# A change to a kernel

A Trainium2 kernel in raw Bass. Each change is traced through the code before it is run; then its result is given, and at the end why.

## The inputs

From the reference program:

~~~python
kernel_name = 'mk_gps_d1_gnn_r32_877eb1'
~~~

The reference program's inputs, by name, type and shape:

~~~text
x: float32 [625, 768]
src: int32 [10625]
dst: int32 [10625]
L0_gnn_W1s: float32 [768, 768]
L0_gnn_b1s: float32 [768]
L0_gnn_W1d: float32 [768, 768]
L0_gnn_b1d: float32 [768]
L0_gnn_attn1: float32 [8, 96]
L0_gnn_ln1_w: float32 [768]
L0_gnn_ln1_b: float32 [768]
L0_gnn_Wos: float32 [768, 768]
L0_gnn_bos: float32 [768]
L0_gnn_Wod: float32 [768, 768]
L0_gnn_bod: float32 [768]
L0_gnn_attno: float32 [1, 768]
L0_gnn_lno_w: float32 [768]
L0_gnn_lno_b: float32 [768]
L0_mix_qkv_w: float32 [2304, 768]
L0_mix_qkv_b: float32 [2304]
L0_mix_proj_w: float32 [768, 768]
L0_mix_proj_b: float32 [768]
L0_mix_proj_mat: float32 [256, 64]
L0_ffn_gate_weight: float32 [8, 768]
L0_ffn_gate_bias: float32 [8]
L0_ffn_w1: float32 [8, 512, 768]
L0_ffn_w2: float32 [8, 768, 512]
L0_ffn_w3: float32 [8, 512, 768]
L0_ffn_sw1: float32 [512, 768]
L0_ffn_sw2: float32 [768, 512]
L0_ffn_sw3: float32 [512, 768]
~~~

## The kernel

This version passes the check below. Parts that the changes do not touch are left out, as marked.

~~~python
from contextlib import ExitStack
import concourse.bass as bass
from concourse import mybir
ACT = mybir.ActivationFunctionType
ALU = mybir.AluOpType
AX = mybir.AxisListType
F32 = mybir.dt.float32
F32R = mybir.dt.float32r
F16 = mybir.dt.float16
I32 = mybir.dt.int32
N = 625
P = 125
T = N // P
# ... lines 14 to 16 left out
TP = 626
# ... lines 18 to 26 left out
EXPERTS = 9
ROUTED = EXPERTS - 1
CAP = 256
BL = CAP // 128
JOBS_MIN = -(-2 * N // CAP) // 2 * 2
JOBS = -(-((2 * N + ROUTED * (CAP - 1)) // CAP) // 2) * 2
NB = (JOBS + 1) * BL
INTER = 512
IC = INTER // 128
# ... lines 36 to 38 left out
PIECE = 1536
def build(nc, x, src, dst, W1s, b1s, W1d, b1d, attn1, ln1_w, ln1_b, Wos, bos, Wod, bod, attno, lno_w,
          lno_b, qkv_wT, qk_bcols, v_brow, proj_wT, proj_b, proj_matT, gate_wT, gate_bias, moe_w, out):
    ctx = ExitStack()
    with ctx:
        def sem(name):
            return ctx.enter_context(nc.semaphore(name))
        def sb(name, shape, dt, stack=ctx):
            return stack.enter_context(nc.sbuf_tensor(name, shape, dt))
        def zone(tensors):
            with ExitStack() as here:
                return [sb(name, shape, dt, here) for name, shape, dt in tensors]
        def dram(name, shape, dt=F32):
            return nc.dram_tensor(name, shape, dt, kind="Internal").ap()
        WL = [DX, D + 1]
        table_src = [dram(f"table_src{l}", (N, WL[l])) for l in range(2)]
# ... lines 55 to 61 stand in the diff
        iota_i = sb("iota_i", [128, TP], I32)
        iota_h = sb("iota_h", [128, TP], F16)
        src_i = sb("src_i", [P, ET], I32)
        dst_i = sb("dst_i", [P, ET], I32)
# ... lines 66 to 68 left out
        idx_all = sb("idx_all", [P, ET, 3], I32)
        idx_cur = sb("idx_cur", [P, G, 3], I32)
# ... lines 71 to 82 left out
        cw = sb("cw", [P, T, EXPERTS], F32)
# ... lines 84 to 87 left out
        gate_g = sb("gate_g", [P, T, 4], F32)
        gate_b = sb("gate_b", [P, 8], F32)
        gate_w_raw = sb("gate_w_raw", [128, KC, 8], F32)
# ... lines 91 to 112 stand in the diff
        lst = sb("lst", [128, NB, 4], I32)
        gather_i = sb("gather_i", [128, BL], I32)
        scatter_i = sb("scatter_i", [128, BL], I32)
        counts, rows = zone([("counts", [P, T, N], F32), ("rows", [P, 4, D], F32)])
        (hid,) = zone([("hid", [128, 2, IC, TP], F32R)])
        hid_s, raw4, raw5, y_1 = zone([("hid_s", [128, 2, IC, CAP], F32R), ("raw4", [128, PIECE], F32),
# ... lines 119 to 124 stand in the diff
        xt_v = xt[:, 0:KC * N].rearrange("p (k n) -> p k n", k=KC)
        x2 = xt[0:P, :].rearrange("p (t d) -> p t d", t=T)
        (at,) = zone([("at", [128, 2, KC, TP], F32R)])
        mix_qt, mix_kt, mix_v, mix_kp, mix_kv = zone([
            ("mix_qt", [128, 2, N], F32), ("mix_kt", [128, 2, N], F32), ("mix_v", [P, 2, T, 2, MD + 1], F32),
            ("mix_kp", [P, 2, T, MF], F32), ("mix_kv", [128, 2, 2, MD + 1], F32)])
        dl1 = zone([("dl_a", [P, N * 8], F32), ("dl_b", [P, N * 8], F32), ("de_a", [P, 8, N], F32),
                    ("de_b", [P, 8, N], F32), ("under_raw", [P, 2 * KC * TP - 5000 + 1], F32), ("dpt", [P, 4 * N], F32)])
        atg0, atg1, y_0 = zone([("atg0", [128, 2, KC, CAP], F32R), ("atg1", [128, 2, KC, CAP], F32R), ("y_0", [128, D], F32)])
        atg, y_sb = [atg0, atg1], [y_0, y_1]
        sb("zone_a", [128, 2 * KC * TP], F32)
        wp0, wp1, wraw0, wraw1, fd_stage = zone([
            ("wp0", [128, 2, KC, HALF], F32R), ("wp1", [128, 2, KC, HALF], F32R),
            ("wraw0", [128, KC, HALF], F32), ("wraw1", [128, KC, HALF], F32), ("fd_stage", [P, T, DX], F32)])
        ring_s, ring_d, hot_s, hot_d = zone([
            ("ring_s", [P, G, DX], F32), ("ring_d", [P, G, DX], F32),
            ("hot_s", [P, G, TP], F16), ("hot_d", [P, G, TP], F16)])
        _, mix_w, pmt, v_row, mix_out, mix_qp = zone([
            ("under_ring", [P, 2 * G * DX], F32), ("mix_w", [128, 2, KC, 3 * 128], F32),
            ("pmt", [128, MF], F32), ("v_row", [1, D], F32), ("mix_out", [P, T, MH, MD + 1], F32),
            ("mix_qp", [128, 2, 2, N], F32)])
        _, wraw9, wp8, wp9 = zone([
# ... lines 147 to 149 left out
        _, neg, elu_o_t, elu_m_t = zone([
            ("under_neg", [P, 6 * KC * HALF + T * DX], F32), ("neg", [P, N], F32),
            ("elu_o", [P, D], F32), ("elu_m", [P, D], F32)])
        dl2, dpt2, elu_o2, elu_m2 = zone([
            ("dl2", [P, T, N], F32), ("dpt2", [P, 4 * N], F32), ("elu_o2", [P, D], F32), ("elu_m2", [P, D], F32)])
        _, gnn, _, xf = zone([
            ("under_gnn", [P, 2 * G * DX], F32), ("gnn", [P, T, D], F32),
            ("under_xf", [P, 6 * 6 * INTER - 2 * G * DX - 2 * T * D], F32), ("xf", [P, T, D], F32)])
        (we,) = zone([("we", [128, 6, 6 * INTER], F32R)])
        _, eraw, silu = zone([("under_we", [128, 6 * 6 * INTER], F32), ("eraw", [128, 3, PIECE], F32),
# ... lines 160 to 164 left out
        ps = ctx.enter_context(nc.psum_tensor("ps", [128, 8, 512], F32))
# ... lines 166 to 170 left out
        ln_var, ln_std, ln_done = sem("ln_var"), sem("ln_std"), sem("ln_done")
# ... lines 172 to 179 left out
        gathered = [[sem(f"gathered{l}_{j}") for j in range(G)] for l in range(2)]
# ... lines 181 to 185 left out
        dl_loaded = [[sem(f"dl_loaded{l}_{i}") for i in range((2, T)[l])] for l in range(2)]
# ... lines 187 to 200 left out
        mixo_done = sem("mixo_done")
        xagain_loaded, xagain_used = sem("xagain_loaded"), sem("xagain_used")
# ... lines 203 to 211 stand in the diff
        y_loaded = [sem(f"y_loaded{t}") for t in range(T)]
        sum_done = sem("sum_done")
        e_hi, e_lo = sem("e_hi"), sem("e_lo")
        up_full, silu_done, hid_f, hid_hi, hid_lo = (sem(n) for n in
            ("up_full", "silu_done", "hid_f", "hid_hi", "hid_lo"))
        down_full, down_used = sem("down_full"), sem("down_used")
        out_stored = sem("out_stored")
        step = sem("step")
        astep = sem("astep")
        def pt_psum(u):
            return ps[0:P, 2 * (u % 2):2 * (u % 2) + 2, :].rearrange("p a b -> p (a b)")[:, 512 - 4 * P:512 + P]
        def tr_psum(n, t):
# ... lines 224 to 232 stand in the diff
            count = eng.value_load(jobs_i[0:1, 0:1], min_val=JOBS_MIN, max_val=JOBS)
            with eng.Fori(JOBS_MIN // 2, JOBS // 2) as m:
                for parity in range(2):
                    with eng.If(count > 2 * m + parity):
                        body(2 * m + parity, parity)
# ... lines 238 to 251 left out
        def row(v):
            return v.rearrange("(a d) -> a d", a=1).to_broadcast([P, D])
        @block.sync
        def _(sp):
# ... lines 256 to 261 left out
            def load_half(q):
                if q >= 2:
                    sp.wait_ge(w_lo, q - 1)
                w, h = half_of[q]
# ... lines 266 to 273 stand in the diff
            load_half(1)
            sp.dma_start(qk_bias[:, :], qk_bcols).then_inc(small_loaded, 16)
            sp.dma_start(gate_b[:, :], gate_bias.rearrange("(a d) -> a d", a=1).to_broadcast([P, 8])).then_inc(small_loaded, 16)
            sp.dma_start(gate_w_raw[:, :, :], gate_wT.rearrange("(k p) n -> p k n", p=128)).then_inc(small_loaded, 16)
            def fill(l, cs):
                for c in cs:
                    sp.dma_start(cell_rows[l][c].rearrange("p (h s) -> p h s", s=N),
                                 neg[:, :].unsqueeze(1).to_broadcast([P, HL[l], N])).then_inc(filled, 16)
# ... lines 282 to 310 left out
            def load_gat2():
                sp.wait_ge(ln_done, 2 * T)
# ... lines 313 to 334 left out
            load_half(8)
            load_half(9)
# ... lines 337 to 351 stand in the diff
            def load_pieces(g, qs):
                at_job = slice(g, g + 1) if isinstance(g, int) else bass.ds(g, 1)
                e = sp.value_load(job_expert[0:1, at_job], min_val=0, max_val=ROUTED)
                for q in qs:
                    if not isinstance(g, int):
                        sp.wait_ge(e_lo, 6 * g + q + 1)
                    elif q < 4:
                        sp.wait_ge(e_lo, (5, 6, 3, 4)[q])
# ... lines 360 to 367 stand in the diff
                load_pieces(g, range(6))
            count = sp.value_load(jobs_i[0:1, 0:1], min_val=JOBS_MIN, max_val=JOBS)
            with sp.Fori(JOBS_MIN, JOBS) as g:
# ... lines 371 to 377 stand in the diff
            for t in range(T):
                sp.wait_ge(sum_done, 2 * t + 2)
# ... lines 380 to 382 left out
        def _(pool):
            pool.memset(ident[:, :], 0.0).then_inc(const_ready, 1)
            pool.wait_ge(const_ready, 1)
            pool.affine_select(out=ident[:, :], in_=ident[:, :], compare_op=ALU.not_equal, fill=1.0, base=0,
                               pattern=[[-1, 128]], channel_multiplier=1).then_inc(const_ready, 1)
# ... lines 388 to 402 stand in the diff
                pool.wait_ge(tables_written, TABLES * (l + 1))
                pool.wait_ge(prep_done, 1)
                pool.wait_ge(filled, 160)
                def gather(j):
                    pool.indirect_dma_start(
                        out=ring_s[:, j, 0:WL[l]], out_offset=None, in_=table_src[l],
                        in_offset=bass.IndirectOffsetOnAxis(ap=idx_cur[:, j, 0:1], axis=0)).then_inc(gathered[l][j], 16)
                    pool.indirect_dma_start(
                        out=ring_d[:, j, 0:WL[l]], out_offset=None, in_=table_dst[l],
                        in_offset=bass.IndirectOffsetOnAxis(ap=idx_cur[:, j, 1:2], axis=0)).then_inc(gathered[l][j], 16)
                def scatter(j):
                    pool.indirect_dma_start(
                        out=dense_logits[l], out_offset=bass.IndirectOffsetOnAxis(ap=idx_cur[:, j, 2:3], axis=0),
                        in_=logits[:, j, 0:HL[l]], in_offset=None).then_inc(scattered[l], 16)
                for j in range(G):
                    gather(j)
                def gather_scatter(i, j):
                    pool.wait_ge(edge_done[l], G * i + j + 1)
                    pool.sem_inc(pool_turn, 1)
                    gather(j)
                    if not (isinstance(i, int) and i + j == 0):
                        pool.wait_ge(scattered[l], 16 * (G * i + j))
                    pool.sem_inc(pool_turn, 1)
# ... lines 426 to 428 left out
                with pool.Fori(1, NG - 1) as i:
# ... lines 430 to 433 left out
                    pool.wait_ge(scattered[l], 16 * (G * (NG - 1) + j))
                    scatter(j)
# ... lines 436 to 449 stand in the diff
                pool.wait_ge(gather_i_ready, g + 1)
                for b in range(BL):
                    pool.sem_inc(pool_turn, 1)
                    pool.indirect_dma_start(
# ... lines 454 to 472 stand in the diff
                        in_=y_sb[b][:, :], in_offset=None).then_inc(landed, 16)
            jobs(pool, start, body)
        @block.scalar
        def _(act):
            ticks = [0]
            def after(ins):
                ticks[0] += 1
                ins.then_inc(astep, 1)
                act.wait_ge(astep, ticks[0])
# ... lines 482 to 528 left out
            def dense(l):
# ... lines 530 to 545 left out
                for u in range(H * T + OUT_LAG[l] + (2 if l == 0 else 0)):
# ... lines 547 to 549 left out
                    if 0 <= v < H * T:
# ... lines 551 to 554 left out
                        act.copy(pt[:, m * N:(m + 1) * N], pt_psum(v)).then_inc(pt_copied[l], 1)
# ... lines 556 to 617 left out
            def split_hi(g, qs):
                for q in qs:
# ... lines 620 to 625 left out
                    act.copy(we[:, 2 * m, h * PIECE:(h + 1) * PIECE], src).then_inc(e_hi, 1)
            split_hi(None, range(4))
            act.wait_ge(xf_stored, 16 * T)
            split_hi(None, (4, 5))
            for j in range(IC):
# ... lines 631 to 636 left out
                act.wait_ge(hid_f, j + 1)
                act.copy(hid[:, 0, j, :], silu[:, j % 2, :]).then_inc(hid_hi, 1)
            def tokens_hi(g, parity):
                for b in range(BL):
                    act.wait_ge(tg_full, BL * g + b + 1)
                    act.copy(atg[parity][:, 0, :, b * 128:(b + 1) * 128], tg_psum(b)).then_inc(tg_hi, 1)
            def start():
                act.wait_ge(up_full, IC)
                split_hi(0, range(4))
                tokens_hi(0, 0)
            def body(g, parity):
                act.wait_ge(down_full, 4 * g + 10)
                split_hi(g, (4, 5))
# ... lines 650 to 656 stand in the diff
                    act.activation(silu[:, j % 2, 0:CAP], ps[:, j, 0:CAP], ACT.Silu).then_inc(silu_done, 1)
                    act.wait_ge(hid_f, 4 * g + IC + j + 1)
                    act.copy(hid_s[:, 0, j, :], silu[:, j % 2, 0:CAP]).then_inc(hid_hi, 1)
                split_hi(g + 1, (2, 3))
            jobs(act, start, body)
        @block.vector
        def _(dve):
            ticks = [0]
            def after(ins):
                ticks[0] += 1
                ins.then_inc(step, 1)
                dve.wait_ge(step, ticks[0])
# ... lines 669 to 676 left out
            def normalise(t, src, dst):
                return dve.tensor_scalar(dst, src, mv[:, t, 0:1], rstd[:, t:t + 1], ALU.subtract, ALU.mult)
            def normalise_rows(t, v):
                after(dve.scalar_tensor_tensor(out=v, in0=v, scalar=mv[:, t, 0:1], in1=rows[:, 0, :],
                                               op0=ALU.subtract, op1=ALU.mult))
                return dve.scalar_tensor_tensor(out=v, in0=v, scalar=rstd[:, t:t + 1], in1=rows[:, 1, :],
                                                op0=ALU.mult, op1=ALU.add)
# ... lines 684 to 692 left out
            def products_out(q, dest, bias_row, name, attention=False, tiles=range(T)):
                h = q % 2
                dve.wait_ge(rows_loaded[name], 48 if name == "gat1" else 32 if name == "gat2" else 16)
                for t in tiles:
                    u = 5 * q + t
                    dve.wait_ge(mm_full, u + 1)
                    dve.tensor_tensor(dest[:, t, h * HALF:(h + 1) * HALF], ps[0:P, u % 4, 0:HALF],
                                      rows[:, bias_row, h * HALF:(h + 1) * HALF], ALU.add).then_inc(mm_used, 1)
                    if attention:
# ... lines 702 to 704 left out
                        for a in range(heads * h // 2, heads * (h + 1) // 2):
                            part = slice(a * DH, (a + 1) * DH)
                            last = dve.tensor_tensor_reduce(elu_o_t[:, part], dest[:, t, part], rows[:, 2, part], 0.2, 0.0,
                                                            ALU.mult, ALU.add, dest[:, t, D + a:D + a + 1])
# ... lines 709 to 715 left out
            dve.tensor_copy(iota_h[:, :], iota_i[:, :])
# ... lines 717 to 722 left out
            after(dve.memset(cw[:, :, 8:9], 1.0))
            after(dve.scalar_tensor_tensor(out=idx_all[:, :, 2], in0=dst_f[:, :], scalar=float(N), in1=src_f[:, :],
                                           op0=ALU.mult, op1=ALU.add))
# ... lines 726 to 732 stand in the diff
                    ln_stats(t, b1[:, t, :])
                if 1 <= t <= T:
                    ln_rstd(0, t - 1)
                    normalise(t - 1, b1[:, t - 1, :], b1[:, t - 1, :]).then_inc(ln_done, 1)
# ... lines 737 to 747 left out
            def edges_first():
                DH = D // HEADS1
                dve.wait_ge(prep_done, 1)
                def head(i, j, first):
                    t = i * G + j
                    one = slice(t, t + 1) if isinstance(t, int) else bass.ds(t, 1)
                    if not first:
                        dve.wait_ge(hot_used, t - G + 1)
                    dve.tensor_scalar(hot_s[:, j, :], iota_h[0:P, :], src_f[:, one], None, ALU.is_equal).then_inc(hot_ready, 1)
                    dve.wait_ge(gathered[0][j], 32 * (i + 1))
                    if not first:
                        dve.wait_ge(scattered[0], 16 * (t - G + 1))
                    dve.tensor_copy(idx_cur[:, j, :], idx_all[:, one, :].rearrange("p a b -> p (a b)"))
                    dve.tensor_tensor(ring_s[:, j, :], ring_s[:, j, :], ring_d[:, j, :], ALU.add).then_inc(z_ready, 1)
# ... lines 762 to 778 left out
            def edges_second():
# ... lines 780 to 782 left out
                def tile(i, j, first, base):
# ... lines 784 to 790 left out
                    dve.tensor_tensor(ring_s[:, j, 0:D + 1], ring_s[:, j, 0:D + 1], ring_d[:, j, 0:D + 1], ALU.add).then_inc(step, 1)
                    dve.wait_ge(step, n + 1)
                    dve.scalar_tensor_tensor(out=ring_d[:, j, 0:D], in0=ring_s[:, j, 0:D], scalar=0.0, in1=rows[:, 2, :],
                                             op0=ALU.max, op1=ALU.mult, accum_out=relu_dot[:, j:j + 1]).then_inc(step, 1)
                    dve.wait_ge(step, n + 2)
                    dve.tensor_tensor(logits[:, j, 0:1], relu_dot[:, j:j + 1], ring_s[:, j, D:D + 1], ALU.add).then_inc(edge_done[1], 1)
                base = ticks[0]
# ... lines 798 to 802 left out
                def divide():
# ... lines 804 to 806 left out
                    for t in range(T):
                        dve.tensor_tensor(b1[:, t, :].rearrange("p (h d) -> p h d", d=MD), mix_out[:, t, :, 0:MD],
                                          mix_rden[:, t, :].unsqueeze(2).to_broadcast([P, MH, MD]), ALU.mult).then_inc(mixo_done, 1)
# ... lines 810 to 826 left out
            def dense(l, dest):
# ... lines 828 to 835 left out
                def negate(c):
                    dve.tensor_scalar(mxv[:, c, 0:H], mxv[:, c, 0:H], -1.0, None, ALU.mult).then_inc(max_ready[l], 1)
# ... lines 838 to 851 left out
                for u in range(H * T + OUT_LAG[l] + (2 if l == 0 else 0)):
# ... lines 853 to 860 left out
                    if l == 1 and u == 0:
# ... lines 862 to 866 left out
                        last.then_inc(xagain_used, 1)
                        dve.wait_ge(xagain_used, 1)
# ... lines 869 to 911 left out
                    if l == 0 and rest == 0 and 1 <= c <= T:
# ... lines 913 to 915 left out
                        normalise_rows(c - 1, b1[:, c - 1, :]).then_inc(ln_done, 1)
            def finish(c):
# ... lines 918 to 926 left out
                normalise(c, x2[:, c, :], xf[:, c, :]).then_inc(ln_done, 1)
# ... lines 928 to 962 left out
            after(dve.tensor_scalar(gate_s[:, :, :], gate_s[:, :, :], 1.0, None, ALU.add))
            after(dve.reciprocal(gate_s[:, :, :], gate_s[:, :, :]))
            after(dve.tensor_tensor(gate_k[:, :, :], gate_s[:, :, :], gate_b[:, :].unsqueeze(1).to_broadcast([P, T, 8]), ALU.add))
            pairs = gate_k[:, :, :].rearrange("p t (g e) -> p t g e", e=2)
            after(dve.tensor_tensor(gate_g[:, :, :], pairs[:, :, :, 0], pairs[:, :, :, 1], ALU.add))
            def ranks(score, n):
                after(dve.memset(gate_r[:, :, 0:n], 0.0))
                for i in range(n):
                    o = score[:, :, i:i + 1]
                    if i > 0:
                        dve.tensor_tensor(gate_t[:, :, 0:i], o.to_broadcast([P, T, i]), score[:, :, 0:i], ALU.is_gt)
                    if i + 1 < n:
                        dve.tensor_tensor(gate_t[:, :, i + 1:n], o.to_broadcast([P, T, n - i - 1]), score[:, :, i + 1:n], ALU.is_ge)
                    after(dve.memset(gate_t[:, :, i:i + 1], 0.0))
                    after(dve.tensor_tensor(gate_r[:, :, 0:n], gate_r[:, :, 0:n], gate_t[:, :, 0:n], ALU.add))
            ranks(gate_g, 4)
            after(dve.tensor_scalar(gate_t[:, :, 0:4], gate_r[:, :, 0:4], 2.0, -BIG, ALU.is_ge, ALU.mult))
            gt2 = gate_t[:, :, 0:4].unsqueeze(3).to_broadcast([P, T, 4, 2])
            after(dve.tensor_tensor(pairs, pairs, gt2, ALU.add))
            ranks(gate_k, 8)
            after(dve.tensor_scalar(gate_t[:, :, :], gate_r[:, :, :], 2.0, None, ALU.is_lt))
            after(dve.tensor_tensor(gate_s[:, :, :], gate_s[:, :, :], gate_t[:, :, :], ALU.mult))
            after(dve.tensor_reduce(gate_g[:, :, 0:1].rearrange("p t a -> p (t a)"), gate_s[:, :, :], AX.X, ALU.add))
            after(dve.tensor_scalar(gate_g[:, :, 0:1], gate_g[:, :, 0:1], 1e-6, None, ALU.add))
            after(dve.reciprocal(gate_g[:, :, 0:1], gate_g[:, :, 0:1]))
            after(dve.tensor_tensor(cw[:, :, 0:8], gate_s[:, :, :], gate_g[:, :, 0:1].to_broadcast([P, T, 8]), ALU.mult))
            dve.tensor_scalar(routed[:, :, :], gate_r[:, :, :], 2.0, None, ALU.is_lt).then_inc(routed_ready, 1)
            def entry(j, values, o):
                after(dve.tensor_scalar(step_f[:, :, :], gate_r[:, :, :], float(j), None, ALU.is_equal))
# ... lines 992 to 1003 stand in the diff
                after(dve.tensor_scalar(job_count[:, :], before[:, T, :], 0.0, None, ALU.is_gt))
                for m in range(CAP, N, CAP):
                    after(dve.scalar_tensor_tensor(out=job_count[:, :], in0=before[:, T, :], scalar=float(m),
                                                   in1=job_count[:, :], op0=ALU.is_gt, op1=ALU.add))
# ... lines 1008 to 1028 stand in the diff
                a = 4 * (j % 2) + 2
                dve.wait_ge(silu_done, j + 1)
                dve.tensor_tensor(silu[:, j % 2, 0:314], silu[:, j % 2, 0:314], ps[:, a, 0:314], ALU.mult)
                dve.tensor_tensor(silu[:, j % 2, 314:TP], silu[:, j % 2, 314:TP], ps[:, a + 1, 0:312], ALU.mult).then_inc(hid_f, 1)
# ... lines 1033 to 1040 stand in the diff
                dve.tensor_tensor(x2[:, t, h * HALF:(h + 1) * HALF], x2[:, t, h * HALF:(h + 1) * HALF],
                                  ps[0:P, down_bank(u), 0:HALF], ALU.add).then_inc(down_used, 1)
            def tokens_lo(g, parity):
                for b in range(BL):
                    cols = slice(b * 128, (b + 1) * 128)
                    dve.wait_ge(tg_hi, BL * g + b + 1)
# ... lines 1047 to 1049 left out
                split_lo(0, range(4))
                tokens_lo(0, 0)
            def body(g, parity):
# ... lines 1053 to 1059 stand in the diff
                    dve.tensor_tensor(v, v, ps[:, j, CAP:2 * CAP], ALU.mult).then_inc(hid_f, 1)
# ... lines 1061 to 1067 stand in the diff
                    dve.wait_ge(down_full, 4 * g + 10 + u + 1)
                    dve.tensor_scalar(y_sb[b][:, h * HALF:(h + 1) * HALF], ps[:, 4 + u, 0:HALF], w, None, ALU.mult).then_inc(down_used, 1)
            jobs(dve, start, body)
            for t in range(T):
                dve.wait_ge(y_loaded[t], 16)
                for j in range(2):
                    dve.tensor_tensor(x2[:, t, :], x2[:, t, :], y_in[:, t, j, :], ALU.add).then_inc(sum_done, 1)
# ... lines 1075 to 1077 left out
        def _(pe):
# ... lines 1079 to 1082 left out
            def transposes(n, t, src):
                if n == 2:
                    pe.wait_ge(mixo_done, t + 1)
                else:
                    pe.wait_ge(ln_done, (n - (n == 3)) * T + t + 1)
# ... lines 1088 to 1116 left out
            def count(j, start):
# ... lines 1118 to 1232 left out
            transposes(3, 3, xf)
# ... lines 1234 to 1237 left out
            transposes(3, 4, xf)
# ... lines 1239 to 1243 left out
            for j in range(IC):
                if j == 1:
                    pe.wait_ge(gate_exp, 1)
                if j >= 2:
                    pe.wait_ge(hid_f, j - 1)
# ... lines 1249 to 1275 stand in the diff
                                   lambda s: w2v[s][:, k, h * HALF:(h + 1) * HALF], k == 0, k == IC - 1)
                        if k == IC - 1:
                            last.then_inc(down_full, 1)
            def transpose_tokens(g):
                for b in range(BL):
# ... lines 1281 to 1292 left out
            def body(g, parity):
                pe.wait_ge(e_lo, 6 * g + 6 + 2)
                pe.wait_ge(tg_lo, BL * g + BL)
                for j in range(IC):
                    last = up(g, parity, 0, j)
# ... lines 1298 to 1304 stand in the diff
                pe.wait_ge(e_lo, 6 * g + 6 + 6)
                pe.wait_ge(tg_lo, BL * g + 2 * BL)
                for k in range(IC):
                    pe.wait_ge(hid_lo, 4 * g + IC + k + 1)
                    for u in range(4):
                        b, h = u // 2, u % 2
                        last = mm3(ps[:, 4 + u, 0:HALF], lambda s: hid_s[:, s, k, b * 128:(b + 1) * 128],
                                   lambda s: w2v[s][:, k, h * HALF:(h + 1) * HALF], k == 0, k == IC - 1)
                        if k == IC - 1:
                            last.then_inc(down_full, 1)
            jobs(pe, start, body)
# ... lines 1316 to 1325 left out
MIX_STEPS = mixer_steps()
MIX_COLS = ((0, 313), (313, N))
def mix_count(kind, r, h):
    return 1 + max(n for n, s in enumerate(MIX_STEPS) if s[:3] == (kind, r, h))
def mix_bank(n):
    kind, _, h, _ = MIX_STEPS[n]
# ... lines 1332 to 1378 left out
~~~

## The check

Each version is built for the chip and then run in the instruction-level simulator with its race detector on. The run must end, and the outputs must be finite and agree with the reference within bounds. A version can fail by a data race, a semaphore race, a deadlock, NaN or inf, wrong values, a read of memory that it has not written, or a refusal by the build. The simulator fills memory that was never written with NaN and refuses most reads of bytes that still belong to an earlier tile. The race detector takes semaphore waits and drains, with what follows from them, as order. Queue order serves between TensorE's matmuls and transposes, except in the row-tile case below; on another engine it does not order a compute instruction's write after an earlier compute instruction's read, whatever the distance. It also counts as data races, when nothing orders them, two engines on one PSUM bank and 32-partition quadrant, reads included; two matmuls from different row tiles of one tiling mode into one bank and quadrant; and two Pool instructions in which different Q7 cores both read or both write the same 16 partitions, the cores being counted from each operand's start partition. A wait on an engine's compute instruction covers its earlier compute instructions. Most reads of SBUF or PSUM bytes last written under another tensor's name are refused, padding included.

## Change 1, to the kernel above

~~~diff
--- before.py
+++ after.py
@@ -55,7 +55,6 @@
         table_dst = [dram(f"table_dst{l}", (N, WL[l])) for l in range(2)]
         HL = [HEADS1, 1]
         dense_logits = [dram(f"dense_logits{l}", (N * N, HL[l])) for l in range(2)]
-        dispatch = dram("dispatch", (128 * NB, 4), I32)
         xf_rows = dram("xf_rows", (N, D))
         y_rows = dram("y_rows", (2 * N + 128, D))
         ident = sb("ident", [128, 128], F32)
@@ -91,22 +90,25 @@
         gate_w_hi = sb("gate_w_hi", [128, KC, 8], F32R)
         gate_w_lo = sb("gate_w_lo", [128, KC, 8], F32R)
         ones_row = sb("ones_row", [1, P], F32)
-        empty = sb("empty", [128, NB, 4], I32)
-        rec = sb("rec", [P, T, 2, 4], I32)
-        slot_f = sb("slot_f", [P, T, 2], F32)
-        slot_i = sb("slot_i", [P, T, 2], I32)
+        token_i = sb("token_i", [P, T, 2, 2], I32)
+        token_f = sb("token_f", [P, T, 2, 2], F32)
+        empty_i = sb("empty_i", [128, 1], I32)
+        empty_f = sb("empty_f", [128, 1], F32)
+        choice = sb("choice", [P, 3, T, 2], F32)
+        block_hot = sb("block_hot", [P, 2 * T, NB], F32)
+        empty_row = sb("empty_row", [128, NB], F32)
         place = sb("place", [P, T, 8], F32)
         step_f = sb("step_f", [P, T, 8], F32)
         routed = sb("routed", [P, T, 8], F32)
-        numbers_i = sb("numbers_i", [P, JOBS + 1], I32)
-        numbers = sb("numbers", [P, JOBS + 1], F32)
+        numbers = sb("numbers", [P, 128], F32)
         job_count = sb("job_count", [P, 8], F32)
         job_end = sb("job_end", [P, 9], F32)
         job_cmp = sb("job_cmp", [P, JOBS + 1, 8], F32)
         job_expert_f = sb("job_expert_f", [P, JOBS + 1], F32)
         job_expert = sb("job_expert", [P, JOBS + 1], I32)
         jobs_i = sb("jobs_i", [P, 1], I32)
-        entry_f = sb("entry_f", [P, T, 8], F32)
+        blocks_f = sb("blocks_f", [P, T, 8], F32)
+        list_block = sb("list_block", [P, T, 8], F32)
         before = sb("before", [P, T + 1, 8], F32)
         lower = sb("lower", [P, P], F32)
         ones = sb("ones", [P, P], F32)
@@ -119,6 +121,7 @@
                                        ("raw5", [128, PIECE], F32), ("y_1", [128, D], F32)])
         sb("zone_d", [128, T * N + 4 * D], F32)
         raw3, xg = zone([("raw3", [128, PIECE], F32), ("xg", [128, BL, D], F32)])
+        _, slot_hot, entries = zone([("under_hot", [128, PIECE], F32), ("slot_hot", [P, 2 * T, 128], F32), ("entries", [P, 2 * T, NB, 3], F32)])
         fs = sb("fs", [P, T, DX], F32)
         (wraw8,) = zone([("wraw8", [128, KC, HALF], F32)])
         xt = sb("xt", [128, T * D], F32)
@@ -203,9 +206,10 @@
         gate_full, gate_exp, gate_done = sem("gate_full"), sem("gate_exp"), sem("gate_done")
         gw_hi, gw_lo = sem("gw_hi"), sem("gw_lo")
         eraw_loaded = [sem(f"eraw_loaded{i}") for i in range(6)]
-        dispatch_const, empty_stored, xf_stored = sem("dispatch_const"), sem("empty_stored"), sem("xf_stored")
+        dispatch_const, xf_stored = sem("dispatch_const"), sem("xf_stored")
         routed_ready, place_full, place_read = sem("routed_ready"), sem("place_full"), sem("place_read")
-        rec_ready, jobs_ready, landed, list_loaded = (sem(n) for n in ("rec_ready", "jobs_ready", "landed", "list_loaded"))
+        jobs_ready, entries_ready, list_full, list_ready = (sem(n) for n in ("jobs_ready", "entries_ready", "list_full", "list_ready"))
+        landed = sem("landed")
         gather_i_ready, scatter_i_ready = sem("gather_i_ready"), sem("scatter_i_ready")
         xg_loaded = [sem(f"xg_loaded{i}") for i in range(BL)]
         tg_full, tg_hi, tg_lo, w1_used = sem("tg_full"), sem("tg_hi"), sem("tg_lo"), sem("w1_used")
@@ -224,9 +228,13 @@
             b = (0 if n in (1, 3) else 4) + 2 * (t % 2)
             return (ps[:, b:b + 2, :].rearrange("p a b -> p (a b)")[:, 512 - 4 * P:512 + 2 * P]
                     .rearrange("p (k n) -> p k n", k=KC))
+        def first(g):
+            return isinstance(g, int) and g == 0
         def jobs(eng, start, body):
             start()
-            with eng.Fori(0, JOBS_MIN // 2) as m:
+            for g in range(2):
+                body(g, g)
+            with eng.Fori(1, JOBS_MIN // 2) as m:
                 for parity in range(2):
                     body(2 * m + parity, parity)
             eng.wait_ge(jobs_ready, 1)
@@ -266,8 +274,6 @@
                 sp.dma_start(wraw[q][:, :, :], w.rearrange("(k p) n -> p k n", p=128)
                              [:, :, h * HALF:(h + 1) * HALF]).then_inc(raw_loaded[q % 2], 16)
             load_half(0)
-            sp.wait_ge(dispatch_const, 1)
-            sp.dma_start(dispatch.rearrange("(p q) c -> p q c", p=128), empty[:, :, :]).then_inc(empty_stored, 16)
             load_rows(0, b1s, 'gat1')
             load_rows(1, b1d, 'gat1')
             load_rows(2, attn1, 'gat1')
@@ -337,15 +343,19 @@
             sp.wait_ge(tr_full, 3 * T)
             sp.dma_start(b1[:, :, :], x.rearrange("(t p) d -> p t d", p=P)).then_inc(xagain_loaded, 16)
             load_logits(1)
-            for t in range(T):
-                sp.wait_ge(ln_done, 2 * T + t + 1)
-                sp.dma_start(xf_rows[t * P:(t + 1) * P, :], xf[:, t, :]).then_inc(xf_stored, 16)
             def load_piece(e, q, slot):
                 sp.dma_start(raws[slot], moe_w[bass.ds(e, 1) if not isinstance(e, int) else slice(e, e + 1), q, :, :]
                              .rearrange("a p n -> (a p) n")).then_inc(eraw_loaded[slot], 16)
+            def store_xf():
+                for t in range(T):
+                    sp.wait_ge(ln_done, 2 * T + t + 1)
+                    sp.dma_start(xf_rows[t * P:(t + 1) * P, :], xf[:, t, :]).then_inc(xf_stored, 16)
+            sp.wait_ge(xagain_used, 1)
             for q in range(6):
                 if q == 3:
                     sp.wait_ge(agg_full[1], T)
+                if q == 4:
+                    store_xf()
                 if q >= 4:
                     sp.wait_ge(e_lo, q - 3)
                 load_piece(ROUTED, q, q % 4)
@@ -360,8 +370,6 @@
                     load_piece(e, q, q)
             sp.wait_ge(jobs_ready, 1)
             load_pieces(0, range(4))
-            sp.wait_ge(landed, 160)
-            sp.dma_start(lst[:, :, :], dispatch.rearrange("(p q) c -> p q c", p=128)).then_inc(list_loaded, 16)
             sp.wait_ge(down_full, 10)
             load_pieces(0, (4, 5))
             with sp.Fori(1, JOBS_MIN) as g:
@@ -371,7 +379,7 @@
                 with sp.If(count > g):
                     load_pieces(g, range(6))
             load_pieces(count, range(4))
-            sp.wait_ge(landed, 16 * BL * count + 160)
+            sp.wait_ge(landed, 16 * BL * count)
             for t in range(T):
                 sp.dma_start(y_in[:, t, :, :], y_rows[2 * P * t:2 * P * (t + 1), :]
                              .rearrange("(p j) d -> p j d", j=2)).then_inc(y_loaded[t], 16)
@@ -388,15 +396,12 @@
             pool.iota(iota_i[:, :], pattern=[[1, TP]], base=0, channel_multiplier=0).then_inc(const_ready, 1)
             pool.memset(eps_ln[:, :], LN_EPS).then_inc(const_ready, 1)
             pool.memset(neg[:, :], NEG).then_inc(neg_ready, 1)
-            pool.memset(empty[:, :, :], 0)
-            pool.memset(rec[:, :, :, :], 0)
             pool.memset(ones[:, :], 1.0)
             pool.memset(lower[:, :], 1.0).then_inc(pool_const, 1)
             pool.wait_ge(pool_const, 1)
-            pool.iota(empty[:, :, 1], pattern=[[0, NB]], base=2 * N, channel_multiplier=1).then_inc(dispatch_const, 1)
-            pool.iota(rec[:, :, :, 0], pattern=[[P, T], [0, 2]], base=0, channel_multiplier=1)
-            pool.iota(rec[:, :, :, 1], pattern=[[2 * P, T], [1, 2]], base=0, channel_multiplier=2)
-            pool.iota(numbers_i[:, :], pattern=[[1, JOBS + 1]], base=0, channel_multiplier=0)
+            pool.iota(empty_i[:, :], pattern=[[0, 1]], base=2 * N + 1, channel_multiplier=1)
+            pool.iota(token_i[:, :, :, 0], pattern=[[P, T], [0, 2]], base=0, channel_multiplier=1)
+            pool.iota(token_i[:, :, :, 1], pattern=[[2 * P, T], [1, 2]], base=1, channel_multiplier=2).then_inc(dispatch_const, 1)
             pool.affine_select(out=lower[:, :], in_=lower[:, :], compare_op=ALU.is_gt, fill=0.0, base=0,
                                pattern=[[1, P]], channel_multiplier=-1).then_inc(dispatch_const, 1)
             def edges(l):
@@ -436,14 +441,6 @@
             edges(0)
             pool.wait_ge(prep_done, 2)
             edges(1)
-            pool.wait_ge(empty_stored, 16)
-            pool.wait_ge(rec_ready, 1)
-            for n in range(2 * T):
-                if n > 0:
-                    pool.wait_ge(landed, 16 * n)
-                pool.indirect_dma_start(
-                    out=dispatch, out_offset=bass.IndirectOffsetOnAxis(ap=slot_i[:, n // 2, n % 2:n % 2 + 1], axis=0),
-                    in_=rec[:, n // 2, n % 2, :], in_offset=None).then_inc(landed, 16)
             def gather_tokens(g):
                 blocks = slice(BL * g, BL * g + BL) if isinstance(g, int) else bass.ds(BL * g, BL)
                 pool.tensor_copy(gather_i[:, :], lst[:, blocks, 0]).then_inc(gather_i_ready, 1)
@@ -454,19 +451,20 @@
                         out=xg[:, b, :], out_offset=None, in_=xf_rows,
                         in_offset=bass.IndirectOffsetOnAxis(ap=gather_i[:, b:b + 1], axis=0)).then_inc(xg_loaded[b], 16)
             def start():
-                pool.wait_ge(list_loaded, 16)
+                pool.wait_ge(list_ready, 1)
                 pool.wait_ge(xf_stored, 16 * T)
                 gather_tokens(0)
             def body(g, parity):
                 pool.wait_ge(tg_full, BL * g + BL)
                 gather_tokens(g + 1)
-                pool.wait_ge(landed, 16 * BL * g + 160)
+                if not first(g):
+                    pool.wait_ge(landed, 16 * BL * g)
                 pool.tensor_copy(scatter_i[:, :], lst[:, bass.ds(BL * g, BL), 1]).then_inc(scatter_i_ready, 1)
                 pool.wait_ge(scatter_i_ready, g + 1)
                 for b in range(BL):
                     pool.wait_ge(down_used, 4 * g + 10 + 2 * b + 2)
                     if b > 0:
-                        pool.wait_ge(landed, 16 * BL * g + 160 + 16 * b)
+                        pool.wait_ge(landed, 16 * BL * g + 16 * b)
                     pool.sem_inc(pool_turn, 1)
                     pool.indirect_dma_start(
                         out=y_rows, out_offset=bass.IndirectOffsetOnAxis(ap=scatter_i[:, b:b + 1], axis=0),
@@ -650,7 +648,7 @@
                 act.wait_ge(w1_used, g + 1)
                 split_hi(g + 1, (0, 1))
                 for j in range(IC):
-                    if j == IC - 1:
+                    if j == IC - 2:
                         tokens_hi(g + 1, 1 - parity)
                     act.wait_ge(up_full, 4 * g + IC + j + 1)
                     act.wait_ge(hid_lo, 4 * g + IC + j - 1)
@@ -726,7 +724,9 @@
             dve.tensor_scalar(dst_bias[:, :], dst_f[:, :], -0.25, None, ALU.mult)
             first_indices()
             dve.wait_ge(dispatch_const, 2)
-            dve.tensor_copy(numbers[:, :], numbers_i[:, :])
+            dve.tensor_copy(numbers[:, :], iota_i[0:P, 0:128])
+            dve.tensor_copy(token_f[:, :, :, :], token_i[:, :, :, :])
+            dve.tensor_copy(empty_f[:, :], empty_i[:, :])
             for t in range(T + 2):
                 if t < T:
                     dve.wait_ge(x_loaded[t], 16)
@@ -992,12 +992,12 @@
                 after(dve.tensor_tensor(step_f[:, :, :], step_f[:, :, :], values, ALU.mult))
                 after(dve.tensor_reduce(o, step_f[:, :, :], AX.X, ALU.add))
             for j in range(2):
-                entry(j, cw[:, :, 0:8], rec[:, :, j, 2].bitcast(F32))
+                entry(j, cw[:, :, 0:8], choice[:, 2, :, j])
             after(dve.memset(before[:, 0, :], 0.0))
             def places():
                 dve.wait_ge(place_full, 1)
-                dve.tensor_copy(place[:, :, :], ps[0:P, 7, 320:360].rearrange("p (t e) -> p t e", t=T))
-                dve.tensor_copy(step_f[:, :, :], ps[0:P, 7, 360:400].rearrange("p (t e) -> p t e", t=T)).then_inc(place_read, 1)
+                dve.tensor_copy(place[:, :, :], ps[0:P, 3, 320:360].rearrange("p (t e) -> p t e", t=T))
+                dve.tensor_copy(step_f[:, :, :], ps[0:P, 3, 360:400].rearrange("p (t e) -> p t e", t=T)).then_inc(place_read, 1)
                 dve.wait_ge(place_read, 1)
                 for t in range(T):
                     after(dve.tensor_tensor(before[:, t + 1, :], before[:, t, :], step_f[:, t, :], ALU.add))
@@ -1008,21 +1008,40 @@
                 after(dve.memset(job_end[:, 0:1], 0.0))
                 for e in range(ROUTED):
                     after(dve.tensor_tensor(job_end[:, e + 1:e + 2], job_end[:, e:e + 1], job_count[:, e:e + 1], ALU.add))
-                after(dve.tensor_tensor(job_cmp[:, :, :], numbers[:, :].unsqueeze(2).to_broadcast([P, JOBS + 1, 8]),
+                after(dve.tensor_tensor(job_cmp[:, :, :], numbers[:, 0:JOBS + 1].unsqueeze(2).to_broadcast([P, JOBS + 1, 8]),
                                         job_end[:, 1:9].unsqueeze(1).to_broadcast([P, JOBS + 1, 8]), ALU.is_ge))
                 after(dve.tensor_reduce(job_expert_f[:, :], job_cmp[:, :, :], AX.X, ALU.add))
                 dve.tensor_copy(job_expert[:, :], job_expert_f[:, :])
                 dve.tensor_copy(jobs_i[:, :], job_end[:, 8:9]).then_inc(jobs_ready, 1)
                 after(dve.tensor_tensor(place[:, :, :], place[:, :, :], before[:, 0:T, :], ALU.add))
-                after(dve.tensor_scalar(entry_f[:, :, :], job_end[:, 0:8].unsqueeze(1).to_broadcast([P, T, 8]), float(BL), None, ALU.mult))
-                after(dve.scalar_tensor_tensor(out=entry_f[:, :, :], in0=place[:, :, :], scalar=float(NB), in1=entry_f[:, :, :],
-                                               op0=ALU.mult, op1=ALU.add))
-                for m in range(128, N, 128):
-                    after(dve.tensor_scalar(step_f[:, :, :], place[:, :, :], float(m), 1.0 - NB * 128, ALU.is_ge, ALU.mult))
-                    after(dve.tensor_tensor(entry_f[:, :, :], entry_f[:, :, :], step_f[:, :, :], ALU.add))
+                after(dve.tensor_scalar(list_block[:, :, :], job_end[:, 0:8].unsqueeze(1).to_broadcast([P, T, 8]), float(BL), None, ALU.mult))
+                after(dve.tensor_scalar(blocks_f[:, :, :], place[:, :, :], 128.0, None, ALU.is_ge))
+                for m in range(256, N, 128):
+                    after(dve.scalar_tensor_tensor(out=blocks_f[:, :, :], in0=place[:, :, :], scalar=float(m),
+                                                   in1=blocks_f[:, :, :], op0=ALU.is_ge, op1=ALU.add))
+                dve.scalar_tensor_tensor(out=place[:, :, :], in0=blocks_f[:, :, :], scalar=-128.0, in1=place[:, :, :],
+                                         op0=ALU.mult, op1=ALU.add)
+                after(dve.tensor_tensor(list_block[:, :, :], list_block[:, :, :], blocks_f[:, :, :], ALU.add))
                 for j in range(2):
-                    entry(j, entry_f[:, :, :], slot_f[:, :, j])
-                dve.tensor_copy(slot_i[:, :, :], slot_f[:, :, :]).then_inc(rec_ready, 1)
+                    entry(j, place[:, :, :], choice[:, 0, :, j])
+                    entry(j, list_block[:, :, :], choice[:, 1, :, j])
+                def of_choice(c, width):
+                    return choice[:, c, :, :].rearrange("p t j -> p (t j)").unsqueeze(2).to_broadcast([P, 2 * T, width])
+                dve.tensor_tensor(slot_hot[:, :, :], numbers[:, :].unsqueeze(1).to_broadcast([P, 2 * T, 128]), of_choice(0, 128), ALU.is_equal)
+                after(dve.tensor_tensor(block_hot[:, :, :], numbers[:, 0:NB].unsqueeze(1).to_broadcast([P, 2 * T, NB]), of_choice(1, NB), ALU.is_equal))
+                for c in range(3):
+                    v = (of_choice(2, NB) if c == 2 else
+                         token_f[:, :, :, c].rearrange("p t j -> p (t j)").unsqueeze(2).to_broadcast([P, 2 * T, NB]))
+                    last = dve.tensor_tensor(entries[:, :, :, c], block_hot[:, :, :], v, ALU.mult)
+                last.then_inc(entries_ready, 1)
+            def read_list():
+                dve.wait_ge(list_full, 1)
+                v = ps[:, 3, 400:400 + 3 * NB].rearrange("p (b c) -> p b c", c=3)
+                dve.tensor_copy(lst[:, :, 0], v[:, :, 0])
+                dve.tensor_copy(lst[:, :, 2].bitcast(F32), v[:, :, 2])
+                after(dve.tensor_scalar(empty_row[:, :], v[:, :, 1], 0.0, empty_f[:, 0:1], ALU.is_equal, ALU.mult))
+                dve.scalar_tensor_tensor(out=lst[:, :, 1], in0=v[:, :, 1], scalar=-1.0, in1=empty_row[:, :],
+                                         op0=ALU.add, op1=ALU.add).then_inc(list_ready, 1)
             dve.wait_ge(xf_stored, 16 * T)
             split_lo(None, (4, 5))
             for j in range(IC):
@@ -1033,8 +1052,10 @@
                 dve.wait_ge(hid_hi, j + 1)
                 dve.tensor_tensor(hid[:, 1, j, :], silu[:, j % 2, :], hid[:, 0, j, :].bitcast(F32),
                                   ALU.subtract).then_inc(hid_lo, 1)
-                if j == 1:
+                if j == 0:
                     places()
+                if j == 2:
+                    read_list()
             for u in range(10):
                 t, h = u // 2, u % 2
                 dve.wait_ge(down_full, u + 1)
@@ -1053,7 +1074,7 @@
                 split_lo(g, (4, 5))
                 split_lo(g + 1, (0, 1))
                 for j in range(IC):
-                    if j == IC - 1:
+                    if j == IC - 2:
                         tokens_lo(g + 1, 1 - parity)
                     dve.wait_ge(silu_done, 4 * g + IC + j + 1)
                     v = silu[:, j % 2, 0:CAP]
@@ -1061,7 +1082,8 @@
                     dve.wait_ge(hid_hi, 4 * g + IC + j + 1)
                     dve.tensor_tensor(hid_s[:, 1, j, :], v, hid_s[:, 0, j, :].bitcast(F32), ALU.subtract).then_inc(hid_lo, 1)
                 split_lo(g + 1, (2, 3))
-                dve.wait_ge(landed, 16 * BL * g + 160)
+                if not first(g):
+                    dve.wait_ge(landed, 16 * BL * g)
                 for u in range(4):
                     b, h = u // 2, u % 2
                     w = lst[:, bass.ds(BL * g + b, 1), 2].bitcast(F32)
@@ -1249,27 +1271,34 @@
                 for m in range(2):
                     for n, (a, b_) in enumerate(((0, 314), (314, TP))):
                         bank = 4 * (j % 2) + 2 * m + n
-                        if j == 3 and bank == 7:
+                        if j == 2 and bank == 3:
                             pe.wait_ge(place_read, 1)
                         for k in range(KC):
                             last = mm3(ps[:, bank, 0:b_ - a], lambda s: w13[m][s][:, k, j * 128:(j + 1) * 128],
                                        lambda s: at[:, s, k, a:b_], k == 0, k == KC - 1)
                 last.then_inc(up_full, 1)
-                if j == 2:
-                    pe.wait_ge(hid_f, 2)
+                if j == 1:
+                    pe.wait_ge(hid_f, 1)
                     pe.wait_ge(dispatch_const, 2)
                     pe.wait_ge(routed_ready, 1)
                     rt = routed[:, :, :].rearrange("p t e -> p (t e)")
-                    pe.matmul(ps[0:P, 7, 320:360], lower[:, :], rt, start=True, stop=True)
-                    pe.matmul(ps[0:P, 7, 360:400], ones[:, :], rt, start=True, stop=True).then_inc(place_full, 1)
+                    pe.matmul(ps[0:P, 3, 320:360], lower[:, :], rt, start=True, stop=True)
+                    pe.matmul(ps[0:P, 3, 360:400], ones[:, :], rt, start=True, stop=True).then_inc(place_full, 1)
             pe.wait_ge(e_lo, 6)
             pe.wait_ge(hid_f, IC - 1)
+            pe.wait_ge(entries_ready, 1)
+            for n in range(2 * T):
+                last = pe.matmul(ps[:, 3, 400:400 + 3 * NB], slot_hot[:, n, :], entries[:, n, :, :].rearrange("p b c -> p (b c)"),
+                                 start=n == 0, stop=n == 2 * T - 1)
+            last.then_inc(list_full, 1)
             for us in (range(4), range(4, 8), range(8, 10)):
                 for k in range(IC):
                     if us[0] == 0:
                         pe.wait_ge(hid_lo, k + 1)
                     for u in us:
                         t, h = u // 2, u % 2
+                        if u == 3 and k == 0:
+                            pe.wait_ge(list_ready, 1)
                         if u >= 8 and k == 0:
                             pe.wait_ge(down_used, down_bank(u) + 1)
                         last = mm3(ps[0:P, down_bank(u), 0:HALF], lambda s: hid[:, s, k, t * P:(t + 1) * P],
@@ -1298,7 +1327,7 @@
                 last.then_inc(w1_used, 1)
                 pe.wait_ge(e_lo, 6 * g + 6 + 4)
                 for j in range(IC):
-                    if j == IC - 1:
+                    if j == IC - 2:
                         pe.wait_ge(down_used, 4 * g + 10)
                         transpose_tokens(g + 1)
                     up(g, parity, 1, j).then_inc(up_full, 1)
~~~

### Trace

1. Hunks in order.
- DRAM `dispatch` goes. `empty`, `rec`, `slot_*`, `numbers_i` and `entry_f` go; `token_*`, `empty_*`, `choice`, `block_hot`, `empty_row`, `blocks_f` and `list_block` come; `numbers` becomes [P, 128].
- A zone adds `under_hot`, `slot_hot` and `entries` under `fs`.
- Semaphores: `empty_stored`, `rec_ready` and `list_loaded` go; `entries_ready`, `list_full` and `list_ready` come.
- `jobs` peels g = 0 and 1.
- SP: the `dispatch` fill and list load go; `store_xf` moves to q == 4; a wait on `xagain_used` is added; the 160 leaves `landed`.
- Pool: new iotas, no dispatch scatters, `landed` base 0.
- ACT, DVE and PE: token work moves from j = 3 to j = 2.
- DVE: `places` moves to j == 0 and bank 3; `read_list` is new.
- PE: place matmuls follow j == 1 in bank 3; ten list matmuls write bank 3, columns 400:478.

2. Constants: T = 5, BL = 2, JOBS_MIN = 4, JOBS = 12, NB = 26. 3*NB = 78 and 400+78 = 478 ≤ 512, so one bank holds the list. `psum` 512-4P:512+2P gives 6P columns, so KC = 6, D = 768, HALF = 384.

3. Does the new zone fit under `fs`? `under_hot` is 1536, `slot_hot` 1280 and `entries` 780, a sum of 3596 floats. `fs` is T*DX, above 5*768 = 3840, so nothing grows. `raw3` covers 0:1536 and never meets `slot_hot` at 1536:2816. `xg` covers 1536:3072 and overlaps both new tensors. Pool's `start` waits `list_ready`, which DVE raises after `list_full`, which PE raises after its last read of `slot_hot`. The overlap is ordered. Other SBUF growth is about 1.3 KiB per partition, and the total cannot be formed.

4. Are the new tensors written before use? `slot_hot` and `block_hot` are written whole; `entries` gets c = 0, 1, 2; `choice` gets rows 0, 1 and 2 for both j. `numbers` comes from `iota_i[0:P, 0:128]`, a Pool iota. DVE's wait on `dispatch_const` 2 covers that and both `token_i` iotas and `empty_i`, all earlier Pool instructions. `lst` column 3 is never written, and every printed read takes column 0, 1 or 2.

5. Values. `token_f` column 1 is 2P*t + 2p + j + 1, from base=1. In an empty slot the sum is 0, so `empty_row` is 2N+1+p and the result is 2N+p, inside 2N+128 rows. In a filled slot it is row+1-1. `list_block` is job_end*2 plus blocks, counted at 128, then 256, 384, 512; place minus 128*blocks is 0..127. The ten matmuls have `start=n == 0`, so only the first clears the bits and the rest accumulate. Each slot takes one nonzero term. Values agree with the former records.

6. DVE hazards in `places`. The in-place `place` update has no own wait, but the `after` on `list_block` that follows covers it. That second instruction reads `list_block` and `blocks_f`, both already waited for. `slot_hot` is covered likewise, and `last.then_inc(entries_ready, 1)` covers the three `entries` writes. In `read_list`, the last instruction takes `empty_row` after its `after`, with one PSUM input. `empty_f` is a legal [128, 1] pointer scalar.

7. Bank 3 during placing. Up job j = 0 wrote it; DVE's read ends at `hid_f` 1. PE issues j = 1 in banks 4–7, waits `hid_f` 1, then writes bank 3 columns 320:400. DVE reads them after `place_full`. PE at j = 2 writes banks 0–2 meanwhile and stops at `if j == 2 and bank == 3` for `place_read`. Does the pair hang? `routed_ready` and the split for `e_lo` precede the DVE loop; PE's j = 1 needs nothing that DVE issues after `hid_f` 1 in the printed lines. No cycle.

8. Bank 3 during the list. PE waits `hid_f` 3, so DVE has finished j = 2's bank 3, and ACT's banks 0, 1 precede `silu_done` 3. DVE raised `hid_f` 3 and `hid_lo` 3 before entering `read_list`; `entries_ready` came in j == 0. PE's j = 3 needs `hid_f` 2. So PE reaches the list matmuls while DVE waits `list_full`. Then u = 0, 1, 2 need `hid_lo` 1, and u = 3 stops for `list_ready`. `down_bank` is left out; its use with u >= 8 waiting fits u to bank u below 8. `hid_lo` 4 arrives after `read_list`, and k = 3 waits for it after u = 3 passed. No cycle.

9. `store_xf` later: does anything lose an order? Old loads came behind `ln_done` 3T; now q = 0..2 go after `xagain_used` 1. The zone sizes 2GDX + TD + (18432 - 2GDX - 2TD) + TD make `xf` end at 18432, just where `eraw` begins. So `gnn`, `xf` and `neg` (ending at 18329) stay clear of it. `elu_o` and `elu_m` reach past 18432, but on printed uses they serve the attention products and, by name, the first dense pass, before DVE's u == 0 of dense(1). The mixer's tensors end before `tr_full` 3T. How far `wp8`/`wp9` reach is left out; `xagain_used` is raised by the step that adds x again. `raw3` over `fs` still waits `agg_full[1]`.

10. Then ACT's `split_hi(None, range(4))` writes `we` 0:12288, over `gnn` and `dl2`, no longer held by a late `eraw_loaded`. Is that a race? ACT must serve every `ln_std` of `finish`, and those follow DVE's reads; ACT's lines 556 to 617 are left out, so this rests on its queue position. `we` 4, 5 reach `xf` (14592:18432), and both engines still wait `xf_stored` 80 before (4, 5). SP issues those stores at q == 4 before waiting `e_lo`, so ACT and DVE are not starved.

11. `landed`. Pool g = 0: b = 0 has no wait, b = 1 waits 16. g = 1 waits 32, then 48. g = 3 waits 96. SP finally waits 32*count, equal to two scatters per job. DVE waits 32*g before rewriting `y_sb`. At g = 0, `y_0` lies over `at`, but the write follows `down_full` 11, issued after PE's reads of `at`. `y_1` sits at 5120:5888, above `hid` (5008). DVE's reads of `lst` follow `list_ready` through PE's wait and `down_full`.

12. Peeling. `body(0,0)`, `body(1,1)`, then `Fori(1, 2)` give g = 2, 3, and the second loop starts at 4. `start` already passes ints to `split_hi` and `split_lo`; their count lines are left out. `gather_tokens` accepts ints. SP keeps its own loops.

13. Token work at j = 2. PE transposes after `down_used` 4g+10, all drains of earlier jobs, and before up j = 2. ACT has finished j = 1 and waits `tg_full`; DVE finishes j = 1 on `hid_hi`, then waits `tg_hi`. All three moved alike, and Pool's gather for g+1 waits for `tg_full` 2g+2. No cycle. `atg[1 - parity]` was last read by job g-1.

14. The riskiest new access is bank 3, used by up products, places, list and down sums; `pe.wait_ge(place_read, 1)` and the `list_ready` wait at u == 3 close it. The earlier expert loads rest partly on left-out lines, with `xagain_used` as their guard. No fault follows from the printed code, so the forecast is a pass.

Verdict before the run: it passes the check (chance of passing: 77 in 100).

### Result

The version passed the check.

## Why change 1 passed

A near version failed with a data race:

~~~text
RaceCondition: Single-core race (core 0)
WRITE(slot_hot) without proper synchronization with prior op WRITE(raw3) that updates eraw_loaded3 to 32, but this WRITE only waited on eraw_loaded3 >= 16. The prior op is SDMA packets on HWDGE queue of SP (qSPDynamicHW) engines 0,1,2,3,4,5,6,7,8,9,10,11,12,13,14,15 (#107 on engine 0).
Prior Instruction I-263 :  SP DMACopy out=[dt.float32@raw3_set:[[1536, 128], [1, 1536]], R64[SP_bcreg0_lo:SP_bcreg0_hi]] in=[dt.float32@in_moe_w_dram_set:R[SP_tmp_261][[1536, 128], [1, 1536]], R64[SP_bcreg0_lo:SP_bcreg0_hi]] queue=qSPDynamicHW mode=Copy oob_is_err=True cce_op=AluOpType.bypass single_packet=False ant_dge_precooked=True  update:S[eraw_loaded3]+=16
[cut]
~~~

From that version to this one (the hunks that bear on the fault; 6 others are left out):

~~~diff
--- before.py
+++ after.py
@@ -122,5 +122,5 @@
         sb("zone_d", [128, T * N + 4 * D], F32)
         raw3, xg = zone([("raw3", [128, PIECE], F32), ("xg", [128, BL, D], F32)])
-        slot_hot, entries = zone([("slot_hot", [P, 2 * T, 128], F32), ("entries", [P, 2 * T, NB, 3], F32)])
+        _, slot_hot, entries = zone([("under_hot", [128, PIECE], F32), ("slot_hot", [P, 2 * T, 128], F32), ("entries", [P, 2 * T, NB, 3], F32)])
         fs = sb("fs", [P, T, DX], F32)
         (wraw8,) = zone([("wraw8", [128, KC, HALF], F32)])
~~~

The easiest place to break is the scratch for building the list. `places()` raises `jobs_ready` first and writes `slot_hot` and `entries` afterwards. SP waits `sp.wait_ge(jobs_ready, 1)`, then runs `load_pieces(0, range(4))`, whose own waits ask for at most 6 on `e_lo`, the shared expert's pieces. Its q = 3 load refills `raw3` while DVE builds the one-hots, and no printed wait orders DVE behind that second load.

The line that keeps it right is `("under_hot", [128, PIECE], F32)`. It puts `slot_hot` at 1536:2816 and `entries` at 2816:3596 floats, clear of `raw3` at 0:1536.

The near version lacks that pad, so both tensors began on `raw3`. Its message names that pair: `WRITE(slot_hot)` against `WRITE(raw3)`, which takes `eraw_loaded3` to 32 while DVE had waited only for 16. The 16 is the first load, of expert `ROUTED`; the 32 is job 0's.

Both tensors now overlap `xg` at 1536:3072. That overlap is ordered: Pool gathers only after `pool.wait_ge(list_ready, 1)`, and `list_ready` follows `list_full`, raised after PE's last read of both tensors.

The deciding rule comes from the message: an engine's write to bytes that an earlier DMA writes must be ordered after that DMA's completion, which a wait for its full count gives. The Trainium skill's DMA page agrees that the completion semaphore is the order an author has. Behaviour on a chip: not run.

The trace in hindsight. The forecast was right. Step 3 decided it: `raw3` at 0:1536 "never meets `slot_hot` at 1536:2816", and the overlap with `xg` is closed through `list_ready`. It did not say that job 0's reload after `jobs_ready` is what makes the offset necessary. Two details are too wide, and neither changes the forecast. In step 10, `act.copy` writes only even indices of `we`, so ACT does not write all of 0:12288 and leaves 3072:6144 and 9216:12288 alone. In step 5, "one nonzero term" holds for filled slots only. Recounted sums agree: 1536+1280+780 = 3596, columns 400:478, `landed` 16, 32, 48 and 96. Steps 8, 9, 10 and 12 rested partly on left-out lines (`down_bank`, the reach of `wp8`/`wp9`, ACT's lines, the counts in `split_hi` and `split_lo`). The 18329 in step 9 needs DX = 776, which is not printed. Step 3 did not trace earlier uses of `fs` under `slot_hot`. For these doubts the pass shows no fault in the simulator.

To carry over. When new scratch is laid over a staging buffer, list every later DMA refill of that buffer and the semaphore that releases it. If the release comes before the last use of the scratch, make the byte ranges disjoint or hold the refill back until that last use; waiting only for the refill and then writing the scratch could overwrite loaded data that is still to be read.
